# A change to a kernel

A Trainium2 kernel in raw Bass. Each change is traced through the code before it is run; then its result is given, and at the end why.

## The inputs

The reference program's inputs, by name, type and shape:

~~~text
x: float32 [2, 256, 256]
ctx_768: float32 [2, 4096, 192]
mask_BxS_bf1: bool [2, 256]
mask_BxS2_bf1: bool [2, 4096]
L0_xattn_Wq: float32 [256, 256]
L0_xattn_bq: float32 [256]
L0_xattn_Wk: float32 [192, 256]
L0_xattn_bk: float32 [256]
L0_xattn_Wv: float32 [192, 256]
L0_xattn_bv: float32 [256]
L0_xattn_Wo: float32 [256, 256]
L0_xattn_bo: float32 [256]
L0_attn_Uq: float32 [8, 32, 32]
L0_attn_Vq: float32 [8, 32, 32]
L0_attn_bq: float32 [8, 32]
L0_attn_Uk: float32 [8, 32, 32]
L0_attn_Vk: float32 [8, 32, 32]
L0_attn_bk: float32 [8, 32]
L0_attn_Uv: float32 [8, 32, 32]
L0_attn_Vv: float32 [8, 32, 32]
L0_attn_bv: float32 [8, 32]
L0_ffn_gate_w: float32 [16, 256]
L0_ffn_w1: float32 [16, 256, 128]
L0_ffn_w3: float32 [16, 256, 128]
L0_ffn_w2: float32 [16, 128, 256]
L1_xattn_Wq: float32 [256, 128]
L1_xattn_Wk: float32 [192, 128]
L1_xattn_Wv: float32 [192, 256]
L1_xattn_W_film_in: float32 [256, 512]
L1_xattn_b_film_in: float32 [512]
L1_xattn_W_film_out: float32 [256, 512]
L1_xattn_b_film_out: float32 [512]
L1_xattn_g_norm_in: float32 [256]
L1_xattn_b_norm_in: float32 [256]
L1_xattn_g_norm_out: float32 [256]
L1_xattn_b_norm_out: float32 [256]
L1_xattn_g_ffn: float32 [256]
L1_xattn_b_ffn: float32 [256]
L1_xattn_W1: float32 [256, 1024]
L1_xattn_b1: float32 [1024]
L1_xattn_W2: float32 [1024, 256]
L1_xattn_b2: float32 [256]
L1_xattn_log_dt: float32 [256]
L1_xattn_A_re: float32 [256, 64]
L1_xattn_A_im: float32 [256, 64]
L1_xattn_C_re: float32 [256, 64]
L1_xattn_C_im: float32 [256, 64]
L1_xattn_D_skip: float32 [256]
L1_xattn_mod_gate: float32 []
L1_attn_W_Q: float32 [8, 256, 32]
L1_attn_W_K: float32 [8, 256, 32]
L1_attn_W_V: float32 [8, 256, 32]
L1_attn_W_G: float32 [256, 256]
L1_attn_W_O: float32 [256, 256]
L1_attn_gn_weight: float32 [256]
L1_attn_gn_bias: float32 [256]
L1_ffn_W: float32 [32, 256, 256]
L1_ffn_b: float32 [32, 256]
L1_ffn_ids: int32 [8]
L1_ffn_weights: float32 [8]
~~~

## The kernel

This version passes the check below. Parts that the changes do not touch are left out, as marked.

~~~python
import math
import numpy as np
import concourse.bass as bass
from concourse import mybir
F32 = mybir.dt.float32
BF16 = mybir.dt.bfloat16
F32R = mybir.dt.float32r
I32 = mybir.dt.int32
U8 = mybir.dt.uint8
BYTES = {F32: 4, F32R: 4, BF16: 2, I32: 4, U8: 1}
ALU = mybir.AluOpType
ACT = mybir.ActivationFunctionType
AX = mybir.AxisListType
P = 128
D = 256
DC = 192
DCM = DC - P
NB = 2
S = 256
T = NB * S
NT = T // P
# ... lines 22 to 34 left out
class Flag:
    def __init__(self, sem, base):
        self.sem, self.base, self.n = sem, base, 0
    def up(self, ins, by=1):
        self.n += by
        return ins.then_inc(self.sem, by)
    def at(self, n):
        return self.sem, self.base + n
class Steps:
    def __init__(self, eng, own):
        self.eng, self.own, self.last = eng, own, None
    def do(self, ins, flag=None):
        flag = flag or self.own
        flag.up(ins)
        self.last = flag
    def wait(self):
        if self.last:
            self.eng.wait_ge(*self.last.at(self.last.n))
    def then(self, ins, flag=None):
        self.do(ins, flag)
        self.wait()
def constants():
# ... lines 57 to 61 left out
    scale = base ** (pos / base_len)
# ... lines 63 to 66 left out
    for power in (1, -1):
        for f, s in ((np.cos, 1.0), (np.sin, sign)):
            t = np.repeat(f(angle) * scale ** power, 2, axis=0) * s
            tabs.append((t[None] * (gamma ** (power * pos))[:, None, :]).reshape(heads * width, S))
    return {"dft": dft, "rotary": np.stack(tabs).astype(np.float32)}
def build(nc, ins, out):
    pe, act, dve, pool, sp = nc.tensor, nc.scalar, nc.vector, nc.gpsimd, nc.sync
# ... lines 74 to 76 left out
    def sb(name, shape, dt=F32):
        size = -(-math.prod(shape[1:]) * BYTES[dt] // 32) * 32
        spot[0] += size
        assert spot[0] <= END, (name, spot[0] - END)
        return nc.alloc_sbuf_tensor_at(name, shape, dt, offset=spot[0] - size)
    def phase_begins(at=None):
# ... lines 83 to 89 left out
    def flag(name):
        f = Flag(*idle.pop(0)) if idle else Flag(nc.alloc_semaphore(name), 0)
        flags[-1].append(f)
        return f
# ... lines 94 to 97 left out
    def row(name):
        return ins[name].rearrange("(a n) -> a n", a=1)
    def halves(name):
        return ins[name].rearrange("(k p) n -> p k n", p=P)
    phase_begins()
    bank = nc.alloc_psum_tensor("bank", [P, 8, 512], F32)
    ident = sb("ident", [P, P])
    identb = sb("identb", [P, P], BF16)
    ones = sb("ones", [P, 512])
    zeros = sb("zeros", [P, P])
    x = sb("x", [P, NT, D])
    xn = sb("xn", [P, NT, D])
    xT = sb("xT", [P, 2, T])
# ... lines 111 to 116 left out
    turned, xT_made = flag("turned"), flag("xT_made")
    proj_made, x_added = flag("proj_made"), flag("x_added")
    vec = Steps(dve, flag("vec"))
    gps = Steps(pool, flag("gps"))
    def start_sync():
        x_in.up(sp.dma_start(x[:, :, :], ins["x"].rearrange("b (t p) d -> p (b t) d", p=P)), 16)
    def start_vector():
        zeros_made.up(dve.memset(zeros[:, :], 0.0))
        ones_made.up(dve.memset(ones[:, :], 1.0))
        dve.wait_ge(*ident_made.at(1))
        identb_made.up(dve.tensor_copy(identb[:, :], ident[:, :]))
    def start_pool():
        gps.then(pool.memset(ident[:, :], 0.0))
        ident_made.up(pool.affine_select(out=ident[:, :], in_=ident[:, :], compare_op=ALU.not_equal, fill=1.0,
                                         base=0, pattern=[[-1, P]], channel_multiplier=1))
    run(start_sync, start_pool, start_vector)
    def norm_stats(src):
        for i in range(NT):
            vec.do(dve.bn_stats(stats[:, i, :], src[:, i, :]))
        vec.wait()
        for i in range(NT):
            vec.do(dve.bn_aggr(mv[:, i, :], stats[:, i, :]))
        vec.wait()
        ln_var.up(dve.tensor_scalar(rstd[:, :], mv[:, :, 1], EPS, None, ALU.add))
    def norm_apply(dst, src):
        dve.wait_ge(*ln_root.at(ln_var.n))
        vec.then(dve.reciprocal(rstd[:, :], rstd[:, :]))
        for i in range(NT):
            vec.do(dve.tensor_scalar(dst[:, i, :], src[:, i, :], mv[:, i, 0:1], rstd[:, i:i + 1],
                                     ALU.subtract, ALU.mult), ln_made)
    def norm_vector(dst, src):
        norm_stats(src)
        norm_apply(dst, src)
    def norm_scalar(k):
        act.wait_ge(*ln_var.at(k + 1))
        ln_root.up(act.sqrt(rstd[:, :], rstd[:, :]))
    def turn_tensor(src, banks=(0, 1)):
        for kt in range(2):
            for i in range(NT):
                t = pe.transpose(bank[:, banks[kt], i * P:(i + 1) * P], src(i, kt), ident[:, :])
            turned.up(t)
    def turn_scalar(k, banks=(0, 1)):
        for kt in range(2):
            act.wait_ge(*turned.at(2 * k + kt + 1))
            xT_made.up(act.copy(xT[:, kt, :], bank[:, banks[kt], :]))
    def project_tensor(srcT, w, bias, first_bank):
        for i in range(NT):
            for kt in range(2):
                t = pe.matmul(bank[:, first_bank + i, 0:D], srcT[:, kt, i * P:(i + 1) * P], w[:, kt, :],
                              start=(kt == 0), stop=(kt == 1 and bias is None))
            if bias is not None:
                t = pe.matmul(bank[:, first_bank + i, 0:D], ones[0:1, 0:P], bias, start=False, stop=True)
            proj_made.up(t)
    def add_vector(k, first_bank):
        for i in range(NT):
            dve.wait_ge(*proj_made.at(NT * k + i + 1))
            vec.do(dve.tensor_tensor(x[:, i, :], bank[:, first_bank + i, 0:D], x[:, i, :], ALU.add), x_added)
# ... lines 174 to 194 left out
    def s4_vector():
# ... lines 196 to 223 left out
        rabs_made.up(dve.reciprocal(rabs[:, :], g1[:, :]))
    def s4_tensor():
        pe.wait_ge(*wch_made.at(4))
        for k, src in enumerate(s4_src):
# ... lines 228 to 230 left out
            t = pe.transpose(bank[:, 7, k % 4 * P:(k % 4 + 1) * P], src[:, :, :].rearrange("p t n -> p (t n)"), ident[:, :])
            if k in (3, 5):
                s4_turned.up(t)
    def s4_scalar():
        for k, dst in enumerate(s4_dst):
# ... lines 236 to 238 left out
            s4T_made.up(act.copy(dst[:, :], bank[:, 7, k % 4 * P:(k % 4 + 1) * P]))
# ... lines 240 to 249 left out
    qf = sb("qf", [P, T])
    qparts = sb("qparts", [P, 2, 2, T], F32R)
# ... lines 252 to 257 left out
    q_stack_d = nc.dram_tensor("q_stack_d", [NH, NROW, S], F32).ap()
    k_parts_d = nc.dram_tensor("k_parts_d", [NB * D, 2, S2], F32).ap()
    k1_parts_d = nc.dram_tensor("k1_parts_d", [NB * P, 3, S2], BF16).ap()
    ctx_d = ins["ctx_768"].rearrange("b (n c p) d -> (b n) p c d", p=P, c=BLK // P)
    w_in_f, w_high, w_low, bias_in, wq_in, q_made, q_taken, q_split, q_stored = (flag(n) for n in (
        "w_in_f", "w_high", "w_low", "bias_in", "wq_in", "q_made", "q_taken", "q_split", "q_stored"))
# ... lines 264 to 269 left out
    def split3_vector(parts, full, rest, done):
# ... lines 271 to 273 left out
        vec.do(dve.tensor_tensor(parts(2), rest, parts(1), ALU.subtract), done)
    def keys_sync():
# ... lines 276 to 281 left out
        q_stored.up(sp.dma_start(q_stack_d[:, MAX_ROW, :].rearrange("h (a n) -> h a n", a=2),
                                 zeros[0:NH, :].rearrange("h (a n) -> h a n", a=1).to_broadcast([NH, 2, P])), 16)
        for name, at, n in WEIGHTS:
            w_in_f.up(sp.dma_start(wraw1[:, at:at + n], ins[name][0:P, :]), 16)
        load(1)
        wq_in.up(sp.dma_start(wq[:, :, :], halves("L0_xattn_Wq")), 16)
        wq_in.up(sp.dma_start(bqc[:, :], ins["L0_xattn_bq"].rearrange("(t p) -> p t", p=P)), 16)
        for n in range(NBLK):
# ... lines 290 to 292 left out
            cols = slice(blk * BLK, (blk + 1) * BLK)
# ... lines 294 to 304 left out
    def store_queries(mt):
        sp.wait_ge(*q_split.at(2 * mt + 2))
        for b in range(NB):
            h0 = b * H0 + mt * (P // D0)
            for r0, kp, qp in STACK:
                q_stored.up(sp.dma_start(q_stack_d[h0:h0 + P // D0, r0:r0 + D0, :], qparts[:, mt, qp, b * S:(b + 1) * S].bitcast(F32)), 16)
    def keys_scalar():
        for half in range(2):
            for name, at, n in WEIGHTS:
                w_in_f.up(act.dma_start(wraw2[half * DCM:(half + 1) * DCM, at:at + n], ins[name][P:DC, :]), 16)
        bias_in.up(act.dma_start(bkc[:, :], ins["L0_xattn_bk"].rearrange("(t p) -> p t", p=P)), 16)
        bias_in.up(act.dma_start(bvb[:, 0, :], row("L0_xattn_bv").to_broadcast([P, D])), 16)
        for tile, n in ((are, "A_re"), (aim, "A_im"), (cre, "C_re"), (cim, "C_im")):
            s4_in.up(act.dma_start(tile[:, :, :], ins["L1_xattn_" + n].rearrange("(t p) n -> p t n", p=P)), 16)
        s4_in.up(act.dma_start(ldt[:, :], ins["L1_xattn_log_dt"].rearrange("(t p) -> p t", p=P)), 16)
        s4 = s4_scalar()
        def split_turned(n):
# ... lines 322 to 325 left out
            c_high.up(act.copy(ch[j][:, :], bank[:, 0, :]))
            c_high.up(act.copy(c2[j][0:DCM, :], bank[0:DCM, 1, :]))
        act.wait_ge(*w_in_f.at(16 * 9))
        w_high.up(act.copy(w1h[:, :], wraw1[:, :]))
        w_high.up(act.copy(w2h[:, :], wraw2[:, :]))
        split_turned(0)
        act.wait_ge(*bias_in.at(32))
        for n in range(NBLK):
            if n + 1 < NBLK:
                split_turned(n + 1)
            if n == 1:
                norm_scalar(0)
            for m in range(3):
# ... lines 339 to 341 left out
                if m < 2:
                    kh_done.up(act.activation(kparts[n % 2][:, m, 0, :], bank[:, 2 + m, :], ACT.Identity, bias=bkc[:, m:m + 1]))
                else:
                    kh_done.up(act.copy(k1parts[n % 2][:, 0, :], bank[:, 2 + m, :]))
            if n in (3, 4):
                act.wait_ge(*turned.at(n - 2))
                xT_made.up(act.copy(xT[:, n - 3, :], bank[:, 7, :]))
# ... lines 349 to 363 left out
    def keys_vector():
# ... lines 365 to 376 left out
        def query(mt):
# ... lines 378 to 380 left out
            q_taken.up(dve.tensor_scalar(qf[:, :], bank[:, 7, :], bqc[:, mt:mt + 1], float(D0) ** -0.5, ALU.add, ALU.mult))
# ... lines 382 to 388 left out
        for n in range(NBLK):
# ... lines 390 to 400 left out
            for h in range(2):
# ... lines 402 to 405 left out
                v_copied.up(dve.tensor_tensor(V[:, c0:c0 + 2, :, 0:D0],
                                              bank[:, 5 + h, :].rearrange("p (c h d) -> p c h d", c=2, h=H0),
                                              bvb[:, :, :].rearrange("p a (h d) -> p a h d", h=H0).to_broadcast([P, 2, H0, D0]),
                                              ALU.add))
            if n == 0:
                dve.wait_ge(*x_in.at(16))
                norm_stats(x)
            if n == 1:
                norm_apply(xn, x)
# ... lines 415 to 418 left out
    def keys_tensor():
        s4 = s4_tensor()
        def turn_block(n):
# ... lines 422 to 424 left out
            for c in range(BLK // P):
                pe.transpose(bank[:, 0, c * P:(c + 1) * P], cx[n % 2][:, c, 0:P], ident[:, :])
                t = pe.transpose(bank[0:DCM, 1, c * P:(c + 1) * P], cx[n % 2][:, c, P:DC], ident[:, :])
            ctx_turned.up(t)
        def turn_tokens(kt):
            if kt == 0:
                pe.wait_ge(*ln_made.at(4))
            else:
                pe.wait_ge(*xT_made.at(1))
            for i in range(NT):
                t = pe.transpose(bank[:, 7, i * P:(i + 1) * P], xn[:, i, kt * P:(kt + 1) * P], ident[:, :])
            turned.up(t)
        def queries(mt):
            pe.wait_ge(*wq_in.at(32))
            pe.wait_ge(*xT_made.at(2))
            if mt:
                pe.wait_ge(*q_taken.at(1))
            for kt in range(2):
                t = pe.matmul(bank[:, 7, :], wq[:, kt, mt * P:(mt + 1) * P], xT[:, kt, :], start=(kt == 0), stop=(kt == 1))
# ... lines 444 to 449 left out
        for n in range(NBLK):
# ... lines 451 to 456 left out
            for m, at in ((0, 0), (1, P), (2, 2 * D)):
                if n:
                    pe.wait_ge(*kl_done.at(3 * (n - 1) + m + 1))
                for k, (w, c) in enumerate(products):
                    t = pe.matmul(bank[:, 2 + m, :], w[:, at:at + P], c[:, :], start=(k == 0), stop=(k == 4))
                k_made.up(t)
            for q in range(BLK // P):
# ... lines 464 to 466 left out
                for k, (w, c) in enumerate(products):
# ... lines 468 to 483 left out
    qs = [sb(f"qs{j}", [P, S], F32R) for j in range(3)]
    pT = sb("pT", [P, 8, 2 * S])
# ... lines 486 to 488 left out
    oT = sb("oT", [P, 2 * S])
# ... lines 490 to 517 left out
    place = {what: at for at, what in enumerate(passing)}
    def powers_pool():
# ... lines 520 to 567 left out
        def extend(pw, m, cur):
            zb = [q[:, :].rearrange("p (q a g) -> p q a g", q=4, a=1).to_broadcast([P, 4, min(m, LA // 4), 32]) for q in zz[cur]]
# ... lines 570 to 582 left out
    def heads_sync():
# ... lines 584 to 589 left out
        def load_keys(p, q):
            if p >= 2:
                sp.wait_ge(*st_made.at(UNITS * (p - 2) + 8 * (q + 1)))
            cols = slice(q * 1024, (q + 1) * 1024)
# ... lines 594 to 611 left out
    def heads_tensor():
        def max_step(p, u):
# ... lines 614 to 622 left out
            for a in range(2):
                rows = slice(HALF_P * a, HALF_P * a + NROW)
# ... lines 625 to 627 left out
        def turn_rows(p):
# ... lines 629 to 631 left out
            for qt in range(2):
                t = pe.transpose(bank[:, 2 * (at % 2), qt * P:(qt + 1) * P], nmax[:, qt, :], ident[:, :])
            max_made.up(t)
        def add_quarters(p):
# ... lines 636 to 638 left out
            for a in range(2):
                for qt in range(2):
                    t = pe.matmul(bank[:, 2 * (at % 2), (2 * a + qt) * 32:(2 * a + qt) * 32 + VW],
                                  oT[:, a * S + qt * P:a * S + (qt + 1) * P], fold[:, :], start=True, stop=True)
            max_made.up(t)
        def scores(p, j):
            at = UNITS * p + 2 * j
            if j == 0:
                pe.wait_ge(*max_read.at(place[p, "rows"] + 1))
            if at >= 2:
                pe.wait_ge(*p_made.at(at - 1))
            for c in range(2):
                k0 = (2 * j + c) * P
                for a in range(2):
                    rows = slice(HALF_P * a, HALF_P * a + NROW)
                    t = pe.matmul(bank[:, 4 + (at + a) % 3, c * S:(c + 1) * S], ks[p % 2][rows, k0:k0 + P],
                                  qs[p % 3][rows, :], start=True, stop=True)
                    if c:
                        st_made.up(t)
        def weigh(p, g, a):
            at = UNITS * p + 4 * g
            b, h = p // (H0 // 2), 2 * p % H0 + a
            pe.wait_ge(*p_made.at(at + 3 + a))
            if g == 0 and a == 0 and p:
                pe.wait_ge(*oT_copied.at(p))
            for c in range(4):
                t = pe.matmul(bank[32 * c:32 * c + VW, 7, a * S:(a + 1) * S], V[:, b * NCH + 4 * g + c, h, :],
                              pT[:, (at + 2 * (c // 2) + a) % 8, c % 2 * S:(c % 2 + 1) * S],
                              start=(g == 0 and a == 0), stop=(g == G - 1 and a == 1))
            pv_made.up(t)
# ... lines 669 to 675 left out
        for at in range(place[1, LEAD - 1] + 1):
            pass_on(*passing[at])
        for p in range(NP_):
            for j in range(16):
                for what in ahead(p, j):
                    pass_on(*what)
                scores(p, j)
                if j == 4 and p:
                    add_quarters(p - 1)
                if j % 2 and (p or j > 1):
                    last = G * p + j // 2 - 1
                    weigh(last // G, last % G, 0)
                    weigh(last // G, last % G, 1)
        for a in range(2):
            weigh(NP_ - 1, G - 1, a)
# ... lines 691 to 693 left out
        pe.wait_ge(*xT_made.at(4))
        pe.wait_ge(*wo_in.at(32))
        project_tensor(xT, wo, bo, 2)
    def heads_scalar():
        for j in range(2):
            for a in range(2):
                r = HALF_P * a + MAX_ROW
                kones_in[j].up(act.dma_start(ks[j][r:r + 1, :].rearrange("p (a n) -> p a n", a=8).bitcast(F32),
                                          ones[0:1, :].rearrange("p (a n) -> p a n", a=1).to_broadcast([1, 8, 512])), 16)
        def exps(p, u):
            at = UNITS * p + u
            act.wait_ge(*st_made.at(at + 1))
            if at >= 8:
                act.wait_ge(*pv_made.at(2 * (at // 4 - 2) + 1 + at % 2))
            p_made.up(act.activation(pT[:, at % 8, :], bank[:, 4 + at % 3, :], ACT.Exp))
        def sum_out(p):
# ... lines 710 to 712 left out
            oT_copied.up(act.copy(oT[:, :], bank[:, 7, :]))
        for p in range(NP_):
            for u in range(UNITS):
                exps(p, u)
# ... lines 717 to 719 left out
        turn_scalar(1)
    def heads_vector():
        def max_step(p, u):
            at, c, qt = place[p, u], u // 2, u % 2
            dve.wait_ge(*max_made.at(at + 1))
            b0 = 2 * (at % 2)
            max_read.up(dve.tensor_reduce(rmax[p % 2][:, :, qt, c], bank[:, b0:b0 + 2, :], AX.X, ALU.max))
            if u == 15:
                dve.wait_ge(*max_read.at(at + 1))
                nmax_made.up(dve.tensor_reduce(nmax[:, :, :].rearrange("p t (a m) -> p a t m", a=2)[:, :, :, MAX_ROW],
                                               rmax[p % 2][:, :, :, :], AX.X, ALU.max, negate=True))
        def copy_rows(p):
            at = place[p, "rows"]
            dve.wait_ge(*max_made.at(at + 1))
            for a in range(2):
                r = HALF_P * a + MAX_ROW
                t = dve.tensor_copy(qs[p % 3][r:r + 1, :], bank[r:r + 1, 2 * (at % 2), 0:S])
            max_read.up(t)
        def divide(p):
            at = place[p, "sums"]
            o = bank[:, 2 * (at % 2), 0:P].rearrange("p (a t k) -> p a t k", a=2, t=2)
            dve.wait_ge(*max_made.at(at + 1))
            if p:
                dve.wait_ge(*max_read.at(place[p - 1, "sums"] + 1))
            den_made.up(dve.reciprocal(rden[:, :, :], o[:, :, :, D0]))
            dve.wait_ge(*den_made.at(p + 1))
            for a in range(2):
                for qt in range(2):
                    t = dve.tensor_scalar(ao[:, p, a, qt, :], o[:, a, qt, 0:D0], rden[:, a, qt:qt + 1], None, ALU.mult)
            max_read.up(t)
        nmax_zeroed.up(dve.memset(nmax[:, :, :], 0.0))
        pv_zeroed.up(dve.memset(bank[:, 7, :], 0.0))
        for q in range(4):
            fold_made.up(dve.tensor_copy(fold[32 * q:32 * q + 32, :], ident[0:32, 0:VW]))
        dve.wait_ge(*nmax_zeroed.at(1))
        for p, u in passing:
            if u == "rows":
                copy_rows(p)
            elif u == "sums":
                divide(p)
            else:
                max_step(p, u)
        dve.wait_ge(*max_read.at(len(passing)))
        for i in range(NT):
            b, qt = i // 2, i % 2
            aoc_made.up(dve.tensor_copy(aoc[:, i, :].rearrange("p (h a d) -> p h a d", h=H0 // 2, a=2),
                                        ao[:, b * H0 // 2:(b + 1) * H0 // 2, :, qt, :]))
        add_vector(0, 2)
    run(heads_sync, powers_pool, heads_vector, heads_scalar, heads_tensor)
# ... lines 769 to 904 stand in the diff
    phase_begins()
    w13 = [sb(f"w13_{i}", [P, 2, 2, FI]) for i in range(4)]
    w2e = [sb(f"w2e_{i}", [P, D]) for i in range(4)]
    gwr = sb("gwr", [NE, D])
    gwT = sb("gwT", [P, 2, NE])
    lg = sb("lg", [P, NT, NE])
    best = sb("best", [P, NT, 8])
    prob = sb("prob", [P, NT, NE + PAD])
    rest = sb("rest", [P, NT, NE + PAD])
    weight = sb("weight", [P, NT, NE])
    nm, den = sb("nm", [P, NT]), sb("den", [P, NT])
    gate = [sb(f"gate{j}", [P, T]) for j in range(2)]
    hid = [sb(f"hid{j}", [P, T]) for j in range(2)]
    w_in = [flag(f"w_in{i}") for i in range(4)]
    gate_in, gw_turned, gwT_made, lg_made, nm_made, prob_made, gu_made, gate_done, hid_done, y_made, y_added = (
        flag(n) for n in ("gate_in", "gw_turned", "gwT_made", "lg_made", "nm_made", "prob_made", "gu_made", "gate_done",
                          "hid_done", "y_made", "y_added"))
    def moe_sync():
        gate_in.up(sp.dma_start(gwr[:, :], ins["L0_ffn_gate_w"]), 16)
        for e in range(NE):
            if e >= 4:
                sp.wait_ge(*y_made.at(e - 3))
            for k, w in enumerate((ins["L0_ffn_w1"], ins["L0_ffn_w3"])):
                w_in[e % 4].up(sp.dma_start(w13[e % 4][:, k, :, :], w[e].rearrange("(k p) i -> p k i", p=P)), 16)
            w_in[e % 4].up(sp.dma_start(w2e[e % 4][:, :], ins["L0_ffn_w2"][e]), 16)
    def moe_tensor():
        pe.wait_ge(*ln_made.at(4 * 3))
        turn_tensor(tokens_of(xn))
        pe.wait_ge(*gate_in.at(16))
        for kt in range(2):
            t = pe.transpose(bank[:, 2, kt * NE:(kt + 1) * NE], gwr[:, kt * P:(kt + 1) * P], ident[0:NE, 0:NE])
        gw_turned.up(t)
        pe.wait_ge(*gwT_made.at(1))
        pe.wait_ge(*xT_made.at(8))
        for i in range(NT):
            for kt in range(2):
                t = pe.matmul(bank[:, 3, i * NE:(i + 1) * NE], xT[:, kt, i * P:(i + 1) * P], gwT[:, kt, :],
                              start=(kt == 0), stop=(kt == 1))
        lg_made.up(t)
        def up(e):
            j = e % 2
            pe.wait_ge(*w_in[e % 4].at(48 * (e // 4 + 1)))
            if e >= 2:
                pe.wait_ge(*hid_done.at(e - 1))
            for k in range(2):
                for kt in range(2):
                    t = pe.matmul(bank[:, 2 * j + k, :], w13[e % 4][:, k, kt, :], xT[:, kt, :], start=(kt == 0), stop=(kt == 1))
            gu_made.up(t)
# ... lines 953 to 967 left out
    def moe_scalar():
        norm_scalar(2)
        turn_scalar(3)
        act.wait_ge(*nm_made.at(1))
        for i in range(NT):
            prob_made.up(act.activation(prob[:, i, 0:NE], lg[:, i, :], ACT.Exp, bias=nm[:, i:i + 1], accum_out=den[:, i:i + 1]))
# ... lines 974 to 978 left out
    def moe_vector():
        norm_vector(xn, x)
# ... lines 981 to 984 left out
        nm_made.up(dve.tensor_reduce(nm[:, :], lg[:, :, :], AX.X, ALU.max, negate=True))
        dve.wait_ge(*prob_made.at(NT))
        for k in range(PAD):
            vec.do(dve.memset(prob[:, :, NE + k:NE + k + 1], -1.0 - k))
        vec.then(dve.reciprocal(den[:, :], den[:, :]))
        for i in range(NT):
            vec.do(dve.tensor_scalar(prob[:, i, 0:NE], prob[:, i, 0:NE], den[:, i:i + 1], None, ALU.mult))
        vec.wait()
        for i in range(NT):
            vec.do(dve.max(best[:, i, :], prob[:, i, :]))
        vec.wait()
        for k in range(PAD):
            vec.do(dve.memset(best[:, :, TOP + k:TOP + k + 1], -1.0 - k))
        vec.wait()
        for i in range(NT):
            vec.do(dve.match_replace(rest[:, i, :], best[:, i, :], prob[:, i, :], 0.0))
        vec.then(dve.tensor_reduce(den[:, :], best[:, :, 0:TOP], AX.X, ALU.add))
        vec.do(dve.reciprocal(den[:, :], den[:, :]))
        vec.then(dve.tensor_tensor(weight[:, :, :], prob[:, :, 0:NE], rest[:, :, 0:NE], ALU.subtract))
        for i in range(NT):
            vec.do(dve.tensor_scalar(weight[:, i, :], weight[:, i, :], den[:, i:i + 1], None, ALU.mult))
        vec.wait()
# ... lines 1007 to 1032 left out
    c0T = [sb("c0T1", [P, T]), sb("c0T2", [DCM, T])]
    Kf = sb("Kf", [P, 2, 2, D])
    phase_begins()
    tabs = sb("tabs", [P, 4, 2, S])
# ... lines 1037 to 1040 left out
    q1f, q1r, q1p = sb("q1f", [P, T]), sb("q1r", [P, T]), sb("q1p", [P, 3, T], BF16)
    kst = sb("kst", [P, LA, 2, 32])
    mask_d = nc.dram_tensor("mask_d", [NB, S2], BF16).ap()
    q1_parts_d = nc.dram_tensor("q1_parts_d", [NB * P, 3, S], BF16).ap()
    K_d = nc.dram_tensor("K_d", [S, D], F32).ap()
# ... lines 1046 to 1049 left out
    def prep_sync():
        wq1_in.up(sp.dma_start(wq1[:, :, :], halves("L1_xattn_Wq")), 16)
        mask_in.up(sp.dma_start(m8[:, :], ins["mask_BxS2_bf1"]), 16)
        for k in range(2):
            tabs_in.up(sp.dma_start(tabs[:, k, :, :], ins["dft"][k].rearrange("(t p) n -> p t n", p=P)), 16)
        sp.wait_ge(*q1_split.at(1))
        for b in range(NB):
            q1_stored.up(sp.dma_start(q1_parts_d[b * P:(b + 1) * P, :, :], q1p[:, :, b * S:(b + 1) * S]), 16)
# ... lines 1058 to 1069 left out
    def prep_tensor():
# ... lines 1071 to 1073 left out
        pe.wait_ge(*xT_made.at(10))
        for kt in range(2):
            t = pe.matmul(bank[:, 2, :], wq1[:, kt, :], xT[:, kt, :], start=(kt == 0), stop=(kt == 1))
        q1_made.up(t)
        pe.wait_ge(*powers_made.at(1))
        for t_ in range(2):
            hs = slice(t_ * NSTATE, (t_ + 1) * NSTATE)
# ... lines 1081 to 1098 left out
    def prep_scalar():
        norm_scalar(3)
        turn_scalar(4)
        norm_scalar(4)
        act.wait_ge(*K_made.at(1))
        for q in range(4):
            rows = slice(32 * q, 32 * q + LB)
            kst_act.up(act.copy(kst[rows, :, 0, :].rearrange("p a g -> p g a"), kp[rows, 0, :, :]))
        for c in range(2):
            act.wait_ge(*Kf_made.at(c + 1))
            Kf_copied.up(act.copy(Kf[:, c, :, :].rearrange("p f d -> p (f d)"), bank[:, 4 + c, :]))
    def prep_vector():
        norm_vector(xt, x)
        vec.wait()
        norm_vector(xh, xt)
# ... lines 1114 to 1119 left out
        for q in range(4):
            rows = slice(32 * q, 32 * q + LB)
# ... lines 1122 to 1132 left out
    STEEP = 2.0 ** 66
    K1s = sb("K1s", [P, H1, S2], BF16)
    qA = sb("qA", [P, NB * H1, S], BF16)
    mq = sb("mq", [P, S2 // 2], BF16)
    qB = sb("qB", [P, NB * H1, S], BF16)
# ... lines 1138 to 1153 left out
    aT = [xT[:, j, :].rearrange("p (c q) -> p c q", c=4) for j in range(2)]
    c0 = xn[:, :, 0:DC]
    tm8 = sb("tm8", [P, NT], U8)
    tmask = sb("tmask", [P, NT])
    ctxn_d = ins["ctx_768"].rearrange("b (c p) d -> b p c d", p=P)
# ... lines 1159 to 1185 left out
    def best_sync():
        def load_keys(b, h):
# ... lines 1188 to 1190 left out
            for s, part in enumerate((0, 1, 2, 0)):
# ... lines 1192 to 1196 left out
        for s, part in enumerate((0, 0, 0, 2)):
# ... lines 1198 to 1202 left out
        tm_in.up(sp.dma_start(tm8[:, :], ins["mask_BxS_bf1"].rearrange("b (t p) -> p (b t)", p=P)), 16)
        next_keys = {2: 0, 4: 1, 7: 2, 10: 3}
        for at in range(NQ * NGRP):
# ... lines 1206 to 1210 left out
    def best_tensor():
        def piece(t, k, nth, cut):
            b, qt, h = t // 8, t // H1 % 2, t % H1
            q = slice(qt * P, (qt + 1) * P)
# ... lines 1215 to 1217 left out
            keys = [slice((2 * k + c) * 512, (2 * k + c + 1) * 512) for c in range(2)]
# ... lines 1219 to 1235 left out
        def sum_over(t):
# ... lines 1237 to 1240 left out
            over_summed.up(pe.matmul(bank[0:1, 6, 0:1], over[:, :], ones[:, 0:1], start=True, stop=True))
        def turn_quad(grp, n):
# ... lines 1243 to 1250 left out
            for c in range(4):
                k0 = (4 * n + c) * P
                m = pe.transpose(bank[:, 6, c * P:(c + 1) * P], total[grp % 3][:, k0:k0 + P], ident[:, :])
# ... lines 1254 to 1288 left out
        for k, (lo, n) in enumerate(((0, P), (P, DCM))):
            for i in range(NT):
                if k == 0:
                    pe.wait_ge(*c0_masked.at(i + 1))
                m = pe.transpose(bank[0:n, 4 + k, i * P:(i + 1) * P], c0[:, i, lo:lo + n], ident[:, :])
            c0_turned.up(m)
    def best_scalar():
        def copy_scores(t, k):
# ... lines 1297 to 1303 left out
            s_taken.up(act.copy(home(t)[:, k * 1024:(k + 1) * 1024], bank[:, b0:b0 + 2, :].rearrange("p c n -> p (c n)")))
        def sum_best(t):
            j = t % 2
            act.wait_ge(*picked.at(t + 1))
            e_summed.up(act.activation(etop[:, :], top[j][:, :], ACT.Exp, bias=ntop[:, j:j + 1], accum_out=ssum[:, j:j + 1]))
        def log_sum(t):
            j = t % 2
            act.wait_ge(*e_summed.at(t + 1))
            lsum_made.up(act.activation(lsum[:, j:j + 1], ssum[:, j:j + 1], ACT.Ln, scale=float(H1)))
        def exp_bias(t):
            j = t % 2
            act.wait_ge(*lsum_made.at(t + 1))
            ebias_made.up(act.activation(ebias[:, j:j + 1], lsum[:, j:j + 1], ACT.Identity, bias=ntop[:, j:j + 1], scale=-1.0))
        def mark_below(t, k):
            if t:
                act.wait_ge(*s_made.at(nth_cut(t - 1, k) + 1))
            part = slice(k * 1024, (k + 1) * 1024)
            below_made.up(act.activation(below[:, part], home(t)[:, part], ACT.Relu, bias=steep_thr[:, t % 2:t % 2 + 1],
                                         scale=-STEEP))
        def exps(t, k):
            nth = nth_cut(t, k)
            b0 = 2 * (nth % 3)
            if k == 0:
                act.wait_ge(*ebias_made.at(t + 1))
            act.wait_ge(*s_made.at(nth + 1))
            s_taken.up(act.activation(home(t)[:, k * 1024:(k + 1) * 1024], bank[:, b0:b0 + 2, :].rearrange("p c n -> p (c n)"),
                                      ACT.Exp, bias=ebias[:, t % 2:t % 2 + 1]))
        def copy_quad(grp, n):
# ... lines 1332 to 1335 left out
            aT_made.up(act.copy(xT[:, at % 2, :], bank[:, 6, :]))
# ... lines 1337 to 1339 left out
        for s in range(NTL + 2):
            for k in range(4):
                if s >= 2:
                    exps(s - 2, k)
# ... lines 1344 to 1357 left out
        for k, n in enumerate((P, DCM)):
            act.wait_ge(*c0_turned.at(k + 1))
            c0T_made.up(act.copy(c0T[k][:, :], bank[0:n, 4 + k, :]))
    def best_vector():
# ... lines 1362 to 1371 left out
        def rounds(t):
# ... lines 1373 to 1378 left out
            dve.tensor_reduce(worst[:, :], cand[:, :, 7], AX.X, ALU.max)
# ... lines 1380 to 1405 left out
        def add_late(t, k):
            part = slice(k * 1024, (k + 1) * 1024)
# ... lines 1408 to 1420 left out
        for r in range(2 * NB):
            consts_made.up(dve.tensor_copy(pick[r][:, :], identb[:, r:r + 1].to_broadcast([P, P])))
# ... lines 1423 to 1440 left out
    def best_pool():
# ... lines 1442 to 1444 left out
        for t in range(LATE):
# ... lines 1446 to 1448 left out
            for k in range(4):
                part = slice(k * 1024, (k + 1) * 1024)
# ... lines 1451 to 1460 left out
    tabs = sb("film_tabs", [P, 4, 2, S])
# ... lines 1462 to 1470 left out
    ctT = sb("ctT", [P, 2, T])
# ... lines 1472 to 1476 left out
    ffh = sb("ffh", [P, MT, T])
    VEC = {n: vecs[:, k, :] for k, n in enumerate(NAMES)}
# ... lines 1479 to 1483 left out
    def film_sync():
        film_in.up(sp.dma_start(wv1[:, :], ins["L1_xattn_Wv"][0:P, :]), 16)
        film_in.up(sp.dma_start(wv2[:, :], ins["L1_xattn_Wv"][P:DC, :]), 16)
        film_in.up(sp.dma_start(mgate[:, :], ins["L1_xattn_mod_gate"].rearrange("(a n) -> a n", a=1).to_broadcast([P, 1])), 16)
        for k, n in enumerate(("in", "out")):
            film_in.up(sp.dma_start(film[:, k, :, :], halves("L1_xattn_W_film_" + n)), 16)
            film_in.up(sp.dma_start(bfilm[:, k, :], row("L1_xattn_b_film_" + n)), 16)
        for k in range(4):
            film_tabs_in.up(sp.dma_start(tabs[:, k, :, :], ins["dft"][k].rearrange("(t p) n -> p t n", p=P)), 16)
        for k, n in enumerate(NAMES):
            vecs_in.up(sp.dma_start(vecs[:, k, :], row("L1_xattn_" + n).to_broadcast([P, D])), 16)
# ... lines 1495 to 1497 left out
        ff_in.up(sp.dma_start(b1[:, :], ins["L1_xattn_b1"].rearrange("(k p) -> p k", p=P)), 16)
    def film_tensor():
# ... lines 1500 to 1504 left out
        for k in range(2):
            if k:
                pe.wait_ge(*mod_copied.at(NT))
            for i in range(NT):
                for kt in range(2):
                    pe.matmul(bank[:, 4 + i, :], ctT[:, kt, i * P:(i + 1) * P], film[:, k, kt, :], start=(kt == 0), stop=False)
                mod_made.up(pe.matmul(bank[:, 4 + i, :], ones[0:1, 0:P], bfilm[0:1, k, :], start=False, stop=True))
# ... lines 1512 to 1521 left out
        for nt in range(2):
            for k, (c, ft) in enumerate(((0, 0), (0, 1), (1, 0), (1, 1))):
# ... lines 1524 to 1529 left out
        pe.wait_ge(*xT_made.at(12))
        for m in range(MT):
            if m >= 2:
                pe.wait_ge(*ffh_made.at(m - 1))
            for kt in range(2):
                t = pe.matmul(bank[:, 2 + m % 2, :], W1[:, kt, m * P:(m + 1) * P], xT[:, kt, :], start=(kt == 0), stop=(kt == 1))
# ... lines 1536 to 1538 left out
        for i in range(NT):
            for m in range(MT):
                pe.matmul(bank[:, 4 + i, 0:D], ffh[:, m, i * P:(i + 1) * P], W2[:, m, :], start=(m == 0), stop=False)
            ff_down.up(pe.matmul(bank[:, 4 + i, 0:D], ones[0:1, 0:P], b2[0:1, :], start=False, stop=True))
    def film_scalar():
        for m in range(2):
            act.wait_ge(*ct_made.at(m + 1))
            ctT_made.up(act.copy(ctT[:, m, :], bank[:, m, :]))
        act.wait_ge(*film_in.at(16 * 7))
        for k in range(2):
            for i in range(NT):
                act.wait_ge(*mod_made.at(NT * k + i + 1))
                mod_copied.up(act.activation(mod[:, k, i, :], bank[:, 4 + i, :], ACT.Copy, scale=mgate[:, 0:1]))
        for c in range(2):
            for ft in range(2):
                act.wait_ge(*Xf_made.at(2 * c + ft + 1))
                Xf_copied.up(act.copy(Xf[:, c, ft, :, :].rearrange("p b d -> p (b d)"), bank[:, c * 2 + ft, :]))
        norm_scalar(5)
        turn_scalar(5, banks=(2, 3))
        act.wait_ge(*ff_in.at(64))
        for m in range(MT):
            act.wait_ge(*ff_up.at(m + 1))
            ffh_made.up(act.activation(ffh[:, m, :], bank[:, 2 + m % 2, :], ACT.Gelu, bias=b1[:, m:m + 1]))
        norm_scalar(6)
    def film_vector():
# ... lines 1564 to 1576 left out
        for ft in range(2):
            kb = [Kf[:, c, ft:ft + 1, :].to_broadcast([P, NB, D]) for c in range(2)]
            Xc, Xs = (Xf[:, c, ft, :, :] for c in range(2))
            for c, (a0, a1, op) in enumerate(((kb[0], kb[1], ALU.subtract), (kb[1], kb[0], ALU.add))):
# ... lines 1581 to 1590 left out
        norm_vector(xh, xt2)
        vec.wait()
# ... lines 1593 to 1598 left out
        dve.wait_ge(*xT_made.at(12))
        norm_vector(xh, xt2)
        vec.wait()
# ... lines 1602 to 1646 left out
    def ret_tensor():
# ... lines 1648 to 1651 left out
        pe.wait_ge(*xT_made.at(14))
# ... lines 1653 to 1689 left out
        pe.wait_ge(*xT_made.at(16))
# ... lines 1691 to 1772 left out
    def adapt_tensor():
# ... lines 1774 to 1781 left out
        pe.wait_ge(*xT_made.at(18))
# ... lines 1783 to 1823 left out
~~~

## The check

Each version is built for the chip and then run in the instruction-level simulator with its race detector on. The run must end, and the outputs must be finite and agree with the reference within bounds. A version can fail by a data race, a semaphore race, a deadlock, NaN or inf, wrong values, a read of memory that it has not written, or a refusal by the build. The simulator fills memory that was never written with NaN and refuses most reads of bytes that still belong to an earlier tile.

## Change 1, to the kernel above

~~~diff
--- before.py
+++ after.py
@@ -769,136 +769,175 @@
     phase_ends()
     phase_ends()
     HA, DA = 8, 32
+    NU = 2 * NT
     phase_begins()
-    lowV = {c: sb(f"lowV{c}", [P, 2, P]) for c in "qkv"}
-    lowU = {c: sb(f"lowU{c}", [P, 2, P]) for c in "qkv"}
-    lowb = sb("lowb", [P, 3, 2])
-    lowbv = sb("lowbv", [1, D])
-    lowT = sb("lowT", [P, 2, T])
+    Vn = {c: sb(f"Vn{c}", [P, 2, DA]) for c in "qkv"}
+    Un = {c: sb(f"Un{c}", [P, 2, DA]) for c in "qkv"}
+    UT = {c: sb(f"UT{c}", [P, 2, DA]) for c in "qkv"}
+    lowW = sb("lowW", [P, 3, 2, DA])
+    lowb = sb("lowb", [P, 2, 2])
+    lowbv = sb("lowbv", [P, 1, D])
     qk = {c: sb(f"low_{c}", [P, 2, T]) for c in "qk"}
     vA = sb("vA", [P, NT, HA, DA + 1])
     sA = sb("sA", [P, HA, S])
-    sAT = sb("sAT", [P, HA, 2, P])
+    sAT = [sb(f"sAT{j}", [P, 4, 2, P]) for j in range(2)]
     mA = sb("mA", [P, HA])
-    oA = sb("oA", [P, NT, HA, DA])
-    rA = sb("rA", [P, HA])
-    low_zeroed, low_in, low_mid, lowT_made, low_up, qk_made, vA_one, lowv_made, vA_made = (flag(n) for n in (
-        "low_zeroed", "low_in", "low_mid", "lowT_made", "low_up", "qk_made", "vA_one", "lowv_made", "vA_made"))
+    oA = sb("oA", [P, 4, DA])
+    rA = sb("rA", [P, 4])
+    low_in, lowb_in, U_turned, lowW_made, lowW_copied, low_up, vA_one, lowv_made, vA_made = (flag(n) for n in (
+        "low_in", "lowb_in", "U_turned", "lowW_made", "lowW_copied", "low_up", "vA_one", "lowv_made", "vA_made"))
+    lowq_scaled, qk_made = flag("lowq_scaled"), [flag(f"qk_made{m}") for m in range(2)]
     sA_scored, mA_made, sA_made, sA_turned, sAT_made, oA_made, oA_read = (flag(n) for n in (
         "sA_scored", "mA_made", "sA_made", "sA_turned", "sAT_made", "oA_made", "oA_read"))
     def low_sync():
-        sp.wait_ge(*low_zeroed.at(6))
-        low_in.up(sp.dma_start(lowbv[:, :], ins["L0_attn_bv"].rearrange("h d -> (h d)").rearrange("(a n) -> a n", a=1)), 16)
-        for k, c in enumerate("qkv"):
-            for h in range(HA):
-                r = slice((h % 4) * DA, (h % 4 + 1) * DA)
-                low_in.up(sp.dma_start(lowV[c][r, h // 4, r], ins["L0_attn_V" + c][h, :, :].rearrange("r d -> d r")), 16)
-                low_in.up(sp.dma_start(lowU[c][r, h // 4, r], ins["L0_attn_U" + c][h, :, :].rearrange("d r -> r d")), 16)
-            for m in range(2):
-                low_in.up(sp.dma_start(lowb[:, k, m:m + 1],
-                                       ins["L0_attn_b" + c][4 * m:4 * m + 4, :].rearrange("h (d a) -> (h d) a", a=1)), 16)
+        for c in "qkv":
+            low_in.up(sp.dma_start(Un[c][:, :, :], ins["L0_attn_U" + c].rearrange("(m h) d r -> (h d) m r", m=2)), 16)
+            low_in.up(sp.dma_start(Vn[c][:, :, :], ins["L0_attn_V" + c].rearrange("(m h) r d -> (h r) m d", m=2)), 16)
+        for k, c in enumerate("qk"):
+            lowb_in.up(sp.dma_start(lowb[:, k, :], ins["L0_attn_b" + c].rearrange("(m h) d -> (h d) m", m=2)), 16)
+        lowb_in.up(sp.dma_start(lowbv[:, 0, :], ins["L0_attn_bv"].rearrange("h d -> (h d)").rearrange("(a n) -> a n", a=1)
+                                .to_broadcast([P, D])), 16)
     def low_pool():
-        for c in "qkv":
-            low_zeroed.up(pool.memset(lowV[c][:, :, :], 0.0))
-            low_zeroed.up(pool.memset(lowU[c][:, :, :], 0.0))
         vA_one.up(pool.memset(vA[:, :, :, DA:DA + 1], 1.0))
     def low_tensor():
-        def score_tile(i):
-            for h in range(HA):
-                r = slice((h % 4) * DA, (h % 4 + 1) * DA)
-                t = pe.matmul(bank[:, h % 4, (h // 4) * S:(h // 4 + 1) * S], qk["q"][r, h // 4, i * P:(i + 1) * P],
-                              qk["k"][r, h // 4, i // 2 * S:(i // 2 + 1) * S], start=True, stop=True)
-            sA_scored.up(t)
+        pe.wait_ge(*low_in.at(16 * 6))
+        for k, c in enumerate("qkv"):
+            pe.wait_ge(*U_turned.at(k + 1))
+            for m in range(2):
+                for h in range(4):
+                    r = slice(h * DA, (h + 1) * DA)
+                    t = pe.matmul(bank[r, 2, (2 * k + m) * DA:(2 * k + m + 1) * DA], Vn[c][r, m, :], UT[c][r, m, :],
+                                  start=True, stop=True)
+        lowW_made.up(t)
         pe.wait_ge(*ln_made.at(4 * 2))
         turn_tensor(tokens_of(xn))
-        pe.wait_ge(*low_in.at(16 * (1 + 3 * (2 * HA + 2))))
-        pe.wait_ge(*xT_made.at(6))
-        for k, c in enumerate("qkv"):
+        pe.wait_ge(*lowW_copied.at(1))
+        for m in range(2):
+            pe.wait_ge(*xT_made.at(5 + m))
+            for k in range(2):
+                for h in range(4):
+                    r = slice(h * DA, (h + 1) * DA)
+                    t = pe.matmul(bank[r, 4 + 2 * m + k, :], lowW[r, k, m, :], xT[r, m, :], start=True, stop=True)
+                low_up.up(t)
+        for i in range(NT):
             for m in range(2):
-                low_mid.up(pe.matmul(bank[:, 2 + m, :], lowV[c][:, m, :], xT[:, m, :], start=True, stop=True))
-                pe.wait_ge(*lowT_made.at(2 * k + m + 1))
-                if c != "v":
-                    if k:
-                        pe.wait_ge(*qk_made.at(2 * (k - 1) + m + 1))
-                    low_up.up(pe.matmul(bank[:, 4 + m, :], lowU[c][:, m, :], lowT[:, m, :], start=True, stop=True))
-        for i in range(NT):
-            b, h = 6 + i // 2, (i % 2) * D
+                for h in range(4):
+                    r, at = slice(h * DA, (h + 1) * DA), (2 * i + m) * DA
+                    t = pe.matmul(bank[:, h, at:at + DA], xT[r, m, i * P:(i + 1) * P], lowW[r, 2, m, :],
+                                  start=True, stop=True)
+            lowv_made.up(t)
+        def scores(i):
+            if i:
+                pe.wait_ge(*sA_made.at(HA * i))
             for m in range(2):
-                o = bank[:, b, h + m * P:h + (m + 1) * P]
-                pe.matmul(o, lowT[:, m, i * P:(i + 1) * P], lowU["v"][:, m, :], start=True, stop=False)
-                t = pe.matmul(o, ones[0:1, 0:P], lowbv[:, m * P:(m + 1) * P], start=False, stop=True)
-        lowv_made.up(t)
-        pe.wait_ge(*qk_made.at(4))
+                if i == 0:
+                    pe.wait_ge(*qk_made[m].at(2))
+                for h in range(4):
+                    r = slice(h * DA, (h + 1) * DA)
+                    t = pe.matmul(bank[:, h, m * S:(m + 1) * S], qk["q"][r, m, i * P:(i + 1) * P],
+                                  qk["k"][r, m, i // 2 * S:(i // 2 + 1) * S], start=True, stop=True)
+            sA_scored.up(t)
+        def turn(u):
+            m = u % 2
+            pe.wait_ge(*sA_made.at(4 * (u + 1)))
+            if u >= 2:
+                pe.wait_ge(*oA_read.at(u - 1))
+            for h in range(4):
+                for k in range(2):
+                    t = pe.transpose(bank[:, 4 + 2 * m + h // 2, (h % 2 * 2 + k) * P:(h % 2 * 2 + k + 1) * P],
+                                     sA[:, 4 * m + h, k * P:(k + 1) * P], ident[:, :])
+            sA_turned.up(t)
+        def weigh(u):
+            i, m = u // 2, u % 2
+            pe.wait_ge(*sAT_made.at(u + 1))
+            for h in range(4):
+                for k in range(2):
+                    t = pe.matmul(bank[:, 4 + 2 * m, h * 64:h * 64 + DA + 1], sAT[m][:, h, k, :],
+                                  vA[:, i // 2 * 2 + k, 4 * m + h, :], start=(k == 0), stop=(k == 1))
+            oA_made.up(t)
         pe.wait_ge(*vA_made.at(NT))
-        score_tile(0)
-        for i in range(NT):
-            b = i // 2
-            pe.wait_ge(*sA_made.at(HA * (i + 1)))
-            if i:
-                pe.wait_ge(*oA_read.at(i))
-            for h in range(HA):
-                for k in range(2):
-                    t = pe.transpose(bank[:, 4 + h // 2, (h % 2) * S + k * P:(h % 2) * S + (k + 1) * P],
-                                     sA[:, h, k * P:(k + 1) * P], ident[:, :])
-            sA_turned.up(t)
+        scores(0)
+        for i in range(NT):
+            turn(2 * i)
+            turn(2 * i + 1)
             if i + 1 < NT:
-                score_tile(i + 1)
-            pe.wait_ge(*sAT_made.at(i + 1))
-            for h in range(HA):
-                for k in range(2):
-                    t = pe.matmul(bank[:, 4, h * 64:h * 64 + DA + 1], sAT[:, h, k, :], vA[:, b * 2 + k, h, :],
-                                  start=(k == 0), stop=(k == 1))
-            oA_made.up(t)
+                scores(i + 1)
+            weigh(2 * i)
+            weigh(2 * i + 1)
     def low_scalar():
-        def exps(i):
+        norm_scalar(1)
+        act.wait_ge(*lowW_made.at(1))
+        lowW_copied.up(act.copy(lowW[:, :, :, :].rearrange("p c m d -> p (c m d)"), bank[:, 2, 0:6 * DA]))
+        turn_scalar(2)
+        for k in range(2):
+            act.wait_ge(*low_up.at(2 + k + 1))
+            if k == 0:
+                act.wait_ge(*lowb_in.at(48))
+                act.wait_ge(*lowq_scaled.at(1))
+                qk_made[1].up(act.activation(qk["q"][:, 1, :], bank[:, 6, :], ACT.Identity, bias=lowb[:, 0, 1:2],
+                                          scale=float(DA) ** -0.5))
+            else:
+                qk_made[1].up(act.activation(qk["k"][:, 1, :], bank[:, 7, :], ACT.Identity, bias=lowb[:, 1, 1:2]))
+        for i in range(NT):
             act.wait_ge(*mA_made.at(i + 1))
-            if i:
-                act.wait_ge(*sA_turned.at(i))
-            for h in range(HA):
-                sA_made.up(act.activation(sA[:, h, :], bank[:, h % 4, (h // 4) * S:(h // 4 + 1) * S], ACT.Exp,
-                                          bias=mA[:, h:h + 1]))
-        norm_scalar(1)
-        turn_scalar(2)
-        for k in range(3):
             for m in range(2):
-                act.wait_ge(*low_mid.at(2 * k + m + 1))
-                lowT_made.up(act.copy(lowT[:, m, :], bank[:, 2 + m, :]))
-        act.wait_ge(*lowv_made.at(1))
-        act.wait_ge(*vA_one.at(1))
-        for i in range(NT):
-            b, h = 6 + i // 2, (i % 2) * D
-            vA_made.up(act.copy(vA[:, i, :, 0:DA], bank[:, b, h:h + D].rearrange("p (h d) -> p h d", h=HA)))
-        for i in range(NT):
-            exps(i)
+                if i:
+                    act.wait_ge(*sA_turned.at(2 * i + m - 1))
+                for h in range(4):
+                    sA_made.up(act.activation(sA[:, 4 * m + h, :], bank[:, h, m * S:(m + 1) * S], ACT.Exp,
+                                              bias=mA[:, 4 * m + h:4 * m + h + 1]))
     def low_vector():
-        norm_vector(xn, x)
-        dve.wait_ge(*low_in.at(16 * (1 + 3 * (2 * HA + 2))))
+        norm_stats(x)
+        dve.wait_ge(*low_in.at(16 * 6))
+        for c in "qkv":
+            U_turned.up(dve.transpose(UT[c][:, :, :].rearrange("p m d -> p (m d)"), Un[c][:, :, :].rearrange("p m r -> p (m r)")))
+        norm_apply(xn, x)
+        vec.wait()
+        dve.wait_ge(*lowb_in.at(48))
+        lowq_scaled.up(dve.tensor_scalar(lowb[:, 0, :], lowb[:, 0, :], float(DA) ** -0.5, None, ALU.mult))
+        dve.wait_ge(*lowq_scaled.at(1))
         for k, c in enumerate("qk"):
+            dve.wait_ge(*low_up.at(k + 1))
+            qk_made[0].up(dve.tensor_scalar(qk[c][:, 0, :], bank[:, 4 + k, :], float(DA) ** -0.5 if c == "q" else 1.0,
+                                            lowb[:, k, 0:1], ALU.mult, ALU.add))
+        dve.wait_ge(*vA_one.at(1))
+        dve.wait_ge(*lowv_made.at(NT))
+        for i in range(NT):
             for m in range(2):
-                dve.wait_ge(*low_up.at(2 * k + m + 1))
-                qk_made.up(dve.tensor_scalar(qk[c][:, m, :], bank[:, 4 + m, :], lowb[:, k, m:m + 1],
-                                             float(DA) ** -0.5 if c == "q" else 1.0, ALU.add, ALU.mult))
+                at = (2 * i + m) * DA
+                t = dve.tensor_tensor(vA[:, i, 4 * m:4 * m + 4, 0:DA], bank[:, 0:4, at:at + DA],
+                                      lowbv[:, 0, m * P:(m + 1) * P].rearrange("p (h d) -> p h d", h=4), ALU.add)
+            vA_made.up(t)
         def maxima(i):
             dve.wait_ge(*sA_scored.at(i + 1))
             if i:
                 dve.wait_ge(*sA_made.at(HA * i))
-            mA_made.up(dve.tensor_reduce(mA[:, :], bank[:, 0:4, :].rearrange("p c (a k) -> p a c k", a=2), AX.X, ALU.max,
-                                         negate=True))
+            mA_made.up(dve.tensor_reduce(mA[:, :].rearrange("p (m h) -> p h m", m=2),
+                                         bank[:, 0:4, :].rearrange("p h (m k) -> p h m k", m=2), AX.X, ALU.max, negate=True))
+        def copy_turned(u):
+            m = u % 2
+            dve.wait_ge(*sA_turned.at(u + 1))
+            if u >= 2:
+                dve.wait_ge(*oA_made.at(u - 1))
+            sAT_made.up(dve.tensor_copy(sAT[m][:, :, :, :].rearrange("p h k q -> p (h k q)"),
+                                        bank[:, 4 + 2 * m:6 + 2 * m, :].rearrange("p a n -> p (a n)")))
+        def divide(u):
+            i, m = u // 2, u % 2
+            dve.wait_ge(*oA_made.at(u + 1))
+            o = bank[:, 4 + 2 * m, 0:256].rearrange("p (h d) -> p h d", h=4)
+            vec.then(dve.reciprocal(rA[:, :], o[:, :, DA]))
+            vec.then(dve.tensor_tensor(oA[:, :, :], o[:, :, 0:DA],
+                                       rA[:, :].rearrange("p (h a) -> p h a", a=1).to_broadcast([P, 4, DA]), ALU.mult), oA_read)
+            vec.then(dve.tensor_tensor(x[:, i, m * P:(m + 1) * P], x[:, i, m * P:(m + 1) * P],
+                                       oA[:, :, :].rearrange("p h d -> p (h d)"), ALU.add))
         maxima(0)
         for i in range(NT):
-            dve.wait_ge(*sA_turned.at(i + 1))
-            sAT_made.up(dve.tensor_copy(sAT[:, :, :, :].rearrange("p h k q -> p (h k q)"),
-                                        bank[:, 4:8, :].rearrange("p a n -> p (a n)")))
+            copy_turned(2 * i)
+            copy_turned(2 * i + 1)
             if i + 1 < NT:
                 maxima(i + 1)
-            dve.wait_ge(*oA_made.at(i + 1))
-            o = bank[:, 4, :].rearrange("p (h d) -> p h d", h=HA)
-            vec.then(dve.reciprocal(rA[:, :], o[:, :, DA]))
-            for h in range(HA - 1):
-                dve.tensor_scalar(oA[:, i, h, :], o[:, h, 0:DA], rA[:, h:h + 1], None, ALU.mult)
-            vec.then(dve.tensor_scalar(oA[:, i, HA - 1, :], o[:, HA - 1, 0:DA], rA[:, HA - 1:HA], None, ALU.mult), oA_read)
-            vec.do(dve.tensor_tensor(x[:, i, :], x[:, i, :], oA[:, i, :, :].rearrange("p h d -> p (h d)"), ALU.add))
-        vec.wait()
+            divide(2 * i)
+            divide(2 * i + 1)
     run(low_pool, low_sync, low_vector, low_scalar, low_tensor)
     phase_ends()
     NE, FI, TOP, PAD = 16, 128, 4, 4
~~~

### Trace

**Step 1. Hunks in order.**
- Tiles: `Vn`, `Un`, `UT` [P,2,32] for each of q, k, v; `lowW` [P,3,2,32]; `lowb` [P,2,2]; `lowbv` [P,1,D]; `sAT` as two tiles; `oA` [P,4,32]; `rA` [P,4].
- Flags: `low_zeroed`, `low_mid`, `lowT_made` go; `lowb_in`, `U_turned`, `lowW_made`, `lowW_copied`, `lowq_scaled` and a list `qk_made[0..1]` come.
- `low_sync`: 6 + 3 DMAs. `low_pool`: only `vA_one`.
- `low_tensor`: folded weights in bank 2, q/k in banks 4-7, v in banks 0-3, then `scores`, `turn`, `weigh` by half tile.
- `low_scalar`: `lowW` copy, half of q/k, exps. `low_vector`: block transposes, the other q/k half, the `vA` add, maxima, copies, divides.

**Step 2. Do the folded weights mean the same?** `Un` is [(h d), m, r], `Vn` is [(h r), m, d]. The Trainium skill's VectorE page says the DVE transpose yields independently transposed 32×32 blocks, so `UT[32h+r, m, d] = U[4m+h, d, r]`. The matmul contracts r: output [d_in, d_out] = sum V[r,d_in]·U[d_out,r]. The old path gave U(Vx), the same product. Column `(2k+m)*32` of bank 2 runs to 192, matching `lowW` flattened as (c m d). All four quadrants are written for all six slots, so the copy reads nothing unwritten.

**Step 3. DMA counts.** `low_in`: 2 per letter, 96 = `16 * 6`. `lowb_in`: 2 + 1 = 3, 48. Both are waited only at full totals. `"(m h) d r -> (h d) m r"` has h and d mergeable. The `lowb` load has a 4-byte last run, the form that `bqc` also uses. The removed wait on `low_zeroed` guarded memsets that are gone. May the DMA reach tiles of the ended phase? The body of `run` and `phase_ends` is left out; the DMA needs the ordering that the old unwaited pool memsets and `moe_sync`'s first DMA need.

**Step 4. Start-up cycle?** DVE: `norm_stats(x)` raises `ln_var` to 2, waits 96, does three transposes, then waits for `ln_root`. ACT: `norm_scalar(1)` needs only `ln_var` 2, then waits `lowW_made`. PE waits `low_in`, then `U_turned` 1, 2, 3, raises `lowW_made`, then waits `ln_made` 8, which DVE reaches through ACT's root. No edge returns. `ln_var.n` is 2 when `norm_apply` is written, so its wait matches.

**Step 5. Tile positions.** Folding uses rows r and output partitions r, tile (32h,32h). Starts 0/32/64/96 are allowed by the TensorE page. Four row tiles write one bank here, and again in bank `4 + 2 * m + k`. Do they collide? The PSUM page measures the error for two row tiles in one bank × quadrant; here each h has its own quadrant. The tiling guide quoted there is stricter, speaking of one bank, so a small doubt stays. For v and scores, where outputs span all partitions, h selects its own bank, so row tiles never share one.

**Step 6. q and k.** PE raises `low_up` as 1 (q,m0,bank 4), 2 (k,m0,5), 3 (q,m1,6), 4 (k,m1,7). DVE waits 1, 2 and reads `4 + k`; ACT waits 3, 4 and reads 6, 7. Scale: old (q+b)·s; new q·s + b·s with `lowb[:,0,:]` scaled once. ACT reads the bias after `lowq_scaled.at(1)`, DVE also waits for it. The k bias is unscaled. Each `qk_made[m]` has one incrementing engine and reaches 2, as `scores(0)` asks.

**Step 7. v.** PE writes banks 0-3 over the turned tokens of banks 0, 1. ACT's reads of those end with `xT_made` 5 and 6; PE has waited 6 at m=1. Bank 2's reader is closed by `lowW_copied.at(1)`. Slot `(2i+m)*32` ends at 256. DVE waits `lowv_made` 4, and adds `bank[:, 0:4, at:at+DA]` (one PSUM input) to `lowbv`, head 4m+h from bank h. The `lowbv` load was waited for through 48. `scores(0)` overwrites banks 0-3 only after `vA_made.at(NT)`; each i raises it once, on the second add of an in-order queue. The ones column reaches PE through DVE's wait on `vA_one`.

**Step 8. Attention loop, scores and exps.** i=0: `maxima(0)` after `sA_scored` 1 writes `mA` as (m h) from banks h, halves m; exps use `mA[4m+h]` with bank h, half m. i=1: `scores(1)` waits `sA_made` 8, so ACT's reads, and DVE's maxima before them, are over. `maxima(1)` waits 8 before changing `mA`. ACT's m=0 waits `sA_turned` 1, m=1 waits 2: the turns that read each half of `sA`. i=3: waits 5 and 6, being u=4 and u=5. These agree.

**Step 9. turn, copy, weigh, divide.** u=0: waits `sA_made` 4, writes banks 4, 5; earlier q/k reads of 4-7 are closed by the `qk_made` waits. u=1: 8, banks 6, 7. u=2: 12 and `oA_read` 1, raised by `divide(0)`. u=7: 32 and `oA_read` 6, raised by `divide(5)`, same m. Flat column `h*256+k*128` equals `sAT`'s (h k q). `weigh(u)` overwrites bank 4+2m after `sAT_made.at(u+1)`. `copy_turned(2)` rewrites `sAT[0]` after `oA_made` 1. Each h group closes before the next start clears the bank's bits, so accumulation holds.

Could `divide(0)` collide with `weigh(1)`? Bank 4 against bank 6: no. `divide` reads columns h*64..h*64+32, all written.

**Step 10. Deadlock in the loop.** PE: scores0, turn0, turn1, scores1, weigh0, weigh1, turn2. DVE: maxima0, copy0, copy1, maxima1, divide0, divide1, copy2. `maxima(1)` needs `scores(1)`, which needs only exps(0). `weigh(0)` needs `copy_turned(0)`, already issued. `turn(2)` needs exps(1) and `divide(0)`; exps(1) need `maxima(1)` and turns 0, 1. The last trip has no scores and drains.

**Step 11. Same-engine hazards.** In `divide` each op uses `vec.then`: `rA`, `oA` and `x` are waited before reuse, including the one flagged `oA_read`. `norm_apply` is followed by `vec.wait()`, so `x` is not updated under a read. The in-place scaling of `lowb` is waited on before use. `reciprocal` and the multiply each have at most one PSUM tensor input.

**Step 12. Build.** The weight, `sAT` and `oA` tiles shrink, so space is not at stake. `NU` is unused. The float32 operand of `dve.transpose` is a point on which the Trainium skill does not say.

**Step 13. Weighing.** No printed line gives a race, wrong index or cycle. The riskiest new access is `turn(u)` overwriting bank 4+2m while `divide(u-2)` may read it, closed by `pe.wait_ge(*oA_read.at(u - 1))`. Remaining doubts are row tiles sharing a bank in separate quadrants and the transpose's build rules. The forecast is a pass.

Verdict before the run: it passes the check (chance of passing: 82 in 100).

### Result

The version passed the check. It also gave the right result on a Trainium2 chip.

## Why change 1 passed

A near version failed with a data race:

~~~text
PsumBankConflict: PSUM bank conflict (core 0): DVE READ(bank) and the earlier PE WRITE(bank) both use PSUM bank 0, partitions 0-31, and nothing orders them: the earlier instruction is PE instruction #3447 and engine DVE is only synchronized with PE instructions through #3438.
Prior Instruction I-9027 :  PE Matmult out=[dt.float32@bank_set+128:[[4096, 128], [1, 32]]] in=[dt.float32@lowW_8706_set+128:[[192, 32], [1, 32]], dt.float32@xT_55_set+256:[[1024, 32], [1, 128]]] start_tensor_calc=True stop_tensor_calc=True tile_size=(32, 128) tile_position=(0, 0) 
[cut]
~~~

From that version to this one (the hunks that bear on the fault; 6 others are left out):

~~~diff
--- before.py
+++ after.py
@@ -916,6 +902,6 @@
                                             lowb[:, k, 0:1], ALU.mult, ALU.add))
         dve.wait_ge(*vA_one.at(1))
-        for i in range(NT):
-            dve.wait_ge(*lowv_made.at(i + 1))
+        dve.wait_ge(*lowv_made.at(NT))
+        for i in range(NT):
             for m in range(2):
                 at = (2 * i + m) * DA
~~~

The easiest place to break is the v product. For each `i` and `m`, PE writes a 32-column slot `at=(2*i+m)*DA` in banks 0 to 3. The `vA` add then reads `bank[:, 0:4, at:at+DA]`. The columns of different `i` are disjoint, but the PSUM page says that two engines on one bank and quadrant collide even on disjoint columns, with no stall. This version waits `dve.wait_ge(*lowv_made.at(NT))`, that is 4, before the first add, so all 32 v matmuls are over. `scores(0)` re-enters those banks only after `pe.wait_ge(*vA_made.at(NT))`.

The near version waited `lowv_made.at(i + 1)` inside the loop. Its message shows a PE write at bank offset 128, with `lowW` at +128 and `xT` at +256. These offsets fit k=2, i=2, m=0, h=0. DVE was synchronized only through #3438 and the write is #3447, nine later. That fits `lowv_made` 1 as the wait behind the read: eight matmuls of i=1, then the first of i=2. The DVE read is not printed, so it is likely the `vA` add of i=0. The rule comes from the message and the PSUM page.

The trace in hindsight. The forecast was right. No single step decided it; it rested on the walk through all waits. Step 7 did record "DVE waits `lowv_made` 4", but never said that this wait keeps the adds off banks PE is still filling, and step 13 named the `oA_read` wait as the riskiest place instead.

Step 12 is false in "The weight, `sAT` and `oA` tiles shrink": `sAT` stays at 8192 bytes per partition, now as two tiles of 4096. The total still falls.

Step 3 rested on the left-out bodies of `run` and `phase_ends`. The result settles step 5's doubt for this layout, row tiles sharing a bank in separate quadrants, on the chip too, and step 12's about the float32 `dve.transpose`.

To carry over. When a whole-batch wait on PSUM results becomes per-slice, or the reverse, check which banks the producer still writes in later trips: disjoint columns of one bank and quadrant do not separate two engines.
